# A change to a kernel

A Trainium2 kernel in raw Bass. Each change is traced through the code before it is run; then its result is given, and at the end why.

## The inputs

The reference program's inputs, by name, type and shape:

~~~text
L0_attn_x: float32 [2, 1024, 256]
L0_attn_wq: float32 [256, 256]
L0_attn_wk: float32 [256, 256]
L0_attn_wv: float32 [256, 256]
L0_attn_wo: float32 [256, 256]
L0_attn_fq1_w: float32 [16, 16]
L0_attn_fq1_b: float32 [16]
L0_attn_fq2_w: float32 [16, 16]
L0_attn_fq2_b: float32 [16]
L0_attn_fk1_w: float32 [16, 16]
L0_attn_fk1_b: float32 [16]
L0_attn_fk2_w: float32 [16, 16]
L0_attn_fk2_b: float32 [16]
L0_attn_norm_w: float32 [16]
L0_ffn_ln1_w: float32 [256]
L0_ffn_wq: float32 [256, 2048]
L0_ffn_wk: float32 [256, 512]
L0_ffn_wv: float32 [256, 512]
L0_ffn_wo: float32 [2048, 256]
L0_ffn_ln2_w: float32 [256]
L0_ffn_gate_w: float32 [256, 8]
L0_ffn_w1: float32 [8, 256, 1024]
L0_ffn_w2: float32 [8, 1024, 256]
L0_ffn_w3: float32 [8, 256, 1024]
~~~

## The kernel

This version passes the check below. Parts that the changes do not touch are left out, as marked.

~~~python
from contextlib import ExitStack
import concourse.bass as bass
from concourse import mybir
F32 = mybir.dt.float32
F32R = mybir.dt.float32r
BF16 = mybir.dt.bfloat16
U32 = mybir.dt.uint32
ALU = mybir.AluOpType
ACT = mybir.ActivationFunctionType
AX = mybir.AxisListType
P = 128
D = 256
KB = D // P
BATCH, SEQ = 2, 1024
NT = BATCH * SEQ // P
# ... lines 16 to 18 left out
NH, NKV, DH = 32, 8, 64
G = NH // NKV
E, F = 8, 1024
FB = F // P
TOPK = 2
UR = 3
FIRST = 9
FULL, MIXED = 24, 3
NS = FIRST + FULL + MIXED
UNIT = P // 2
LOADS = FULL + 2 * MIXED
RUN = LOADS // UR
FOUND = FULL + 3 * MIXED
PLAN = ["F"] * 7 + (["M"] + ["F"] * 6) * 2 + ["M"] + ["F"] * 5
AGAIN = 4
SETTLED = NS - AGAIN
# ... lines 35 to 42 left out
ROWS = 4
# ... lines 44 to 46 left out
STEP_ITEM = ["H0", "H1", "H2", "V2", "F0", "F1", "F2", "V1"]
def item_of(t):
    n, ct = divmod(t, TB)
    kind, i = STEP_ITEM[ct]
# ... lines 51 to 70 left out
def expert_slots():
    slots, fulls, load, mixed = [((x,), x % UR * (FIRST // UR) + x // UR) for x in range(FIRST)], [0] * UR, FIRST, 0
    for kind in PLAN:
# ... lines 74 to 82 left out
SLOTS = expert_slots()
UNIT_OF_LOAD = {x - FIRST: 2 * (column - FIRST) + side for loads, column in SLOTS[FIRST:] for side, x in enumerate(loads)}
UNIT_RUNS = sum(i < UR or UNIT_OF_LOAD[i] != UNIT_OF_LOAD[i - UR] + 2 for i in range(LOADS))
ADDED = [0]
# ... lines 87 to 90 left out
def build(nc, a, out):
    ctx = ExitStack()
    with ctx:
        def sb(name, shape, dt=F32):
            return ctx.enter_context(nc.sbuf_tensor(name, shape, dt))
# ... lines 96 to 113 left out
        def S(name):
            if name not in sems:
                sems[name] = ctx.enter_context(nc.semaphore(name))
            return sems[name]
        bank = [ctx.enter_context(nc.psum_tensor(f"bank{i}", [P, 512], F32)) for i in range(4)]
        wide = ctx.enter_context(nc.psum_tensor("wide", [P, 4, 512], F32))
        x_all = sb("x_all", [P, NT, D])
        acc = sb("acc", [P, NT, D])
# ... lines 122 to 194 left out
        vt = sb("vt", [P, 2, TB, DH])
# ... lines 196 to 236 left out
        full = sb("full", [P, 2, E, NT])
# ... lines 238 to 251 left out
        prod = sb("prod", [P, TOPK, BATCH, E, TB])
# ... lines 253 to 258 left out
        slotei = sb("slotei", [1, FIRST + LOADS], mybir.dt.int32)
# ... lines 260 to 262 left out
        freshi = sb("freshi", [1, FIRST + LOADS], mybir.dt.int32)
        hundreds = sb("hundreds", [P, 2, NT])
        unitno = sb("unitno", [1, FIRST + LOADS])
        restart = sb("restart", [P, E, TB])
        C = TOPK * NT
# ... lines 268 to 279 left out
        torow = sb("torow", [P, NS + MIXED], U32)
# ... lines 281 to 285 left out
        tileno = sb("tileno", [P, NT], BF16)
        token1 = sb("token1", [P, 1])
        nowhere = sb("nowhere", [P, 1])
        relu = [spare[:, i * 4 * P:(i + 1) * 4 * P] for i in range(2)]
        gated = spare[:, 8 * P:(8 + FB) * P].rearrange("p (f c) -> p f c", f=FB)
        xs_sb = [spare[:, (16 + KB * u) * P:(16 + KB * (u + 1)) * P] for u in range(UR)]
# ... lines 292 to 297 stand in the diff
            def sb_early(name, shape, dt):
                return early.enter_context(nc.sbuf_tensor(name, shape, dt))
            khi = sb_early("khi", [P, 3 * HALF], F32R)
            klo = sb_early("klo", [P, 3 * HALF], F32R)
            qhl = sb_early("qhl", [P, G, 3 * HALF], F32R)
        gturn = sb("gturn", [P, FB, P])
# ... lines 304 to 308 left out
        wpart = sb("wpart", [P, FOUND])
        shifted = sb("shifted", [P, MIXED])
        wshifted = sb("wshifted", [P, MIXED])
        passed = sb("passed", [1, LOADS, 2 * E])
# ... lines 313 to 318 stand in the diff
        last_rstd = sb("last_rstd", [P, AGAIN])
        y_sb = [sb(f"y_sb{u}", [P, D]) for u in range(UR)]
        first_hT = spare[:, 0:KB * TB * P].rearrange("p (k n) -> p k n", k=KB)
        first_places = wq_g[:].rearrange("p i k n -> p (i k n)").bitcast(BF16).rearrange("p (c x) -> p c x", c=TOPK * TB)
# ... lines 323 to 329 left out
        def _(sp):
            for n, w in enumerate(("wq", "wk", "wv", "wo")):
                sp.dma_start(wnat[:, n], a[f"L0_attn_{w}"].rearrange("(k p) d -> p k d", p=P)).then_inc(S("wnat_loaded"), 16)
            for t, w in ((ln1, "ln1_w"), (ln2, "ln2_w")):
                for k in range(KB):
                    sp.dma_start(t[:, k:k + 1], a[f"L0_ffn_{w}"][k * P:(k + 1) * P].rearrange("(e o) -> e o", o=1)).then_inc(S("ln_loaded"), 16)
            sp.dma_start(gate[:], a["L0_ffn_gate_w"].rearrange("(k p) e -> p k e", p=P)).then_inc(S("ln_loaded"), 16)
# ... lines 337 to 340 left out
            def load_group(g):
                sp.dma_start(wq_g[:, g % 2], wq_v[:, :, g * (G * DH):(g + 1) * (G * DH)]).then_inc(S(f"w_loaded{g % 2}"), 16)
                sp.dma_start(wkv_g[:, g % 2, :, 0:DH], wk_v[:, :, g * DH:(g + 1) * DH]).then_inc(S(f"w_loaded{g % 2}"), 16)
                sp.dma_start(wkv_g[:, g % 2, :, DH:2 * DH], wv_v[:, :, g * DH:(g + 1) * DH]).then_inc(S(f"w_loaded{g % 2}"), 16)
            load_group(0)
            load_group(1)
            sp.wait_ge(S("ao_psum"), TB)
            for u in range(2):
                for g in range(NKV):
# ... lines 350 to 355 stand in the diff
            w1_v = a["L0_ffn_w1"].rearrange("e (k p) f -> p e k f", p=P)
            w3_v = a["L0_ffn_w3"].rearrange("e (k p) f -> p e k f", p=P)
            w2_v = a["L0_ffn_w2"].rearrange("e (f p) d -> p e f d", p=P)
            h_v = hbuf[0:NT * P].rearrange("(t p) d -> p t d", p=P)
            t_v = tbuf.rearrange("(t p) d -> p t d", p=P)
            sp.wait_ge(S("acc_done"), BATCH * NKV * TB - TB)
            sp.dma_start(h_v[:, 0:TB], acc[:, 0:TB]).then_inc(S("h_stored"), 16)
            def store_rows(i):
                sp.wait_ge(S("t_ready"), i + 1)
                rows = rT_all[:, i % 2, i // 2 * SEQ:(i // 2 + 1) * SEQ].rearrange("p (t c) -> p t c", t=4)
                sp.dma_start(t_v[:, i * 4:(i + 1) * 4], rows).then_inc(S("t_stored"), 16)
            def load_w1(u, e, fresh):
                sp.dma_start(w1_e[u], w1_v[:, bass.ds(e, 1)].rearrange("p o k f -> p (o k) f"), cond=fresh != 0).then_inc(S(f"w1_loaded{u}"), 16)
            def load_w3(u, e, fresh):
                sp.dma_start(w3_e[u], w3_v[:, bass.ds(e, 1)].rearrange("p o k f -> p (o k) f"), cond=fresh != 0).then_inc(S(f"w3_loaded{u}"), 16)
            def load_w2(u, e, fresh):
                sp.dma_start(w2_e[u], w2_v[:, bass.ds(e, 1)].rearrange("p o f d -> p (o f) d"), cond=fresh != 0).then_inc(S(f"w2_loaded{u}"), 16)
            store_rows(0)
            store_rows(1)
            sp.wait_ge(S("slots_known"), 1)
            for load in range(FIRST):
                u = load % UR
                slot = u * (FIRST // UR) + load // UR
                e = sp.value_load(slotei[0:1, slot:slot + 1], min_val=0, max_val=E - 1)
                fresh = sp.value_load(freshi[0:1, slot:slot + 1], min_val=0, max_val=1)
                if load == 0:
                    sp.wait_ge(S("pT_psum"), blocks_before(TILES - 1))
                if load == 2:
                    sp.wait_ge(S("o2_psum"), TILES)
                if load >= UR:
                    sp.wait_ge(S(f"load_used{u}"), load // UR)
                load_w1(u, e, fresh)
                if load == 1:
                    sp.wait_ge(S("o2_psum"), TILES - 1)
                load_w3(u, e, fresh)
                if load == 0:
                    sp.wait_ge(S("pT_psum"), blocks_before(TILES))
                load_w2(u, e, fresh)
                if load == 2:
                    sp.wait_ge(S("acc_done"), BATCH * NKV * TB)
                    sp.dma_start(h_v[:, TB:NT], acc[:, TB:NT]).then_inc(S("h_stored"), 16)
                if load == 7:
# ... lines 398 to 404 stand in the diff
                    e = sp.value_load(slotei[0:1, bass.ds(slot, 1)], min_val=0, max_val=E - 1)
                    fresh = sp.value_load(freshi[0:1, bass.ds(slot, 1)], min_val=0, max_val=1)
# ... lines 407 to 415 stand in the diff
        def _(gp):
            nc.gpsimd.memset(ident[:], 0.0).then_inc(S("constants_ready"), 1)
            nc.gpsimd.memset(tri[:], 1.0).then_inc(S("constants_ready"), 1)
# ... lines 419 to 423 left out
            nc.gpsimd.iota(hundreds[:, 0], [[P, NT]], base=0, channel_multiplier=0,
                           allow_small_or_imprecise_dtypes=True).then_inc(S("constants_ready"), 1)
            nc.gpsimd.iota(hundreds[:, 1], [[P, NT]], base=UNIT, channel_multiplier=0,
# ... lines 427 to 431 left out
            nc.gpsimd.iota(tileno[:], [[1, NT]], base=0, channel_multiplier=0,
                           allow_small_or_imprecise_dtypes=True).then_inc(S("constants_ready"), 1)
            nc.gpsimd.iota(token1[:], [[0, 1]], base=1, channel_multiplier=1,
                           allow_small_or_imprecise_dtypes=True).then_inc(S("constants_ready"), 1)
            nc.gpsimd.iota(nowhere[:], [[0, 1]], base=NT * P + 1, channel_multiplier=1,
                           allow_small_or_imprecise_dtypes=True).then_inc(S("constants_ready"), 1)
# ... lines 438 to 443 stand in the diff
                                    pattern=[[-1, P]], channel_multiplier=1).then_inc(S("constants_ready"), 1)
            nc.gpsimd.affine_select(out=tri[:], in_=tri[:], compare_op=ALU.is_ge, fill=0.0, base=0,
                                    pattern=[[1, P]], channel_multiplier=-1).then_inc(S("constants_ready"), 1)
# ... lines 447 to 450 left out
            nc.gpsimd.memset(starts[:, FIRST:FIRST + LOADS:RUN], 1.0).then_inc(S("constants_ready"), 1)
            gp.wait_ge(S("constants_ready"), 23)
            nc.gpsimd.affine_select(out=headmask[:], in_=headmask[:], compare_op=ALU.is_ge, fill=0.0, base=DK - 1,
                                    pattern=[[DK, HB]], channel_multiplier=-1).then_inc(S("constants_ready"), 1)
            nc.gpsimd.tensor_copy(rep[:], ident[0:DK, 0:DK].rearrange("p (o e) -> p o e", o=1).to_broadcast([DK, HB, DK])).then_inc(S("constants_ready"), 1)
            nc.gpsimd.memset(vp[:], 0.0).then_inc(S("constants_ready"), 1)
            nc.gpsimd.memset(state[:], 0.0).then_inc(S("constants_ready"), 1)
            gp.wait_ge(S("constants_ready"), NCONST - 3)
            nc.gpsimd.tensor_scalar(bd[:], headmask[:].rearrange("p (h o) -> p h o", o=1).to_broadcast([P, HB, DK]), 1.0 / DK, None, ALU.mult).then_inc(S("constants_ready"), 1)
            nc.gpsimd.tensor_tensor(rowpairs[:], headmask[:, 0:2 * HR], headmask[:, 2 * HR:4 * HR], ALU.add).then_inc(S("constants_ready"), 1)
            gp.wait_ge(S("constants_ready"), NCONST - 1)
# ... lines 462 to 464 left out
            for u in range(UR):
                at = 0
                while at < RUN:
                    first = UNIT_OF_LOAD[at * UR + u]
                    run = 1
                    while at + run < RUN and UNIT_OF_LOAD[(at + run) * UR + u] == first + 2 * run:
                        run += 1
                    nc.gpsimd.iota(unitno[:, FIRST + u * RUN + at:FIRST + u * RUN + at + run], [[2, run]], base=first, channel_multiplier=0,
                                   allow_small_or_imprecise_dtypes=True).then_inc(S("constants_ready"), 1)
                    at += run
            def power(i, n, dst, src, asked, given):
                gp.wait_ge(S(asked), i + 1)
                nc.gpsimd.tensor_tensor(dst, src, neghalf[:].to_broadcast([P, n]), ALU.pow).then_inc(S(given), 1)
            def x_power(part):
                gp.wait_ge(S("ve_x"), part + 1)
                dst = x_part(hrstd, part)
                nc.gpsimd.tensor_tensor(dst, x_part(hve, part), neghalf[:].rearrange("p (o t) -> p o t", o=1).to_broadcast(dst.shape), ALU.pow).then_inc(S("rstd_x"), 1)
            x_power(0)
            def pair_step(s):
                front, mid, back = s < TB, 1 <= s <= TB, 2 <= s <= TB + 1
                if back:
                    power(s - 2, BATCH, rstds["ao"], ves["ao"], "ve_ao", "rstd_ao")
                    gp.wait_ge(S("aon_ready"), s - 1)
                    xb = x_pairs(x_all, s - 2)
                    nc.gpsimd.tensor_tensor(xb, xb, aon, ALU.add).then_inc(S("x1_ready"), 1)
                if mid and s < TB:
                    gp.wait_ge(S("o_psum"), s)
                    gp.wait_ge(S("kvt_ready"), s)
                    nc.gpsimd.tensor_tensor(state, state, kvt, ALU.add).then_inc(S("state_ready"), 1)
                if front:
                    gp.wait_ge(S("qT_ready"), s + 1)
                    if s:
                        gp.wait_ge(S("scores1"), 2 * s - 1)
                    nc.gpsimd.tensor_tensor(qx[:, 0].rearrange("p b h c -> p h b c"), qT[:, 0].rearrange("p (o b) c -> p o b c", o=1).to_broadcast([P, HR, BATCH, P]),
                                            rowmask[:].rearrange("p (h o q) -> p h o q", o=1, q=1).to_broadcast([P, HR, BATCH, P]), ALU.mult).then_inc(S("qx0_ready"), 1)
# ... lines 500 to 504 left out
            def double(n, half):
                i = n * 2 + half
                cols = slice(place_in_half(n, half), place_in_half(n, half) + HALF)
                gp.wait_ge(S("khi_ready"), i + 1)
                if i:
                    gp.wait_ge(S("k_doubled"), i)
                nc.gpsimd.tensor_copy(khi[DH:P, cols], khi[0:DH, cols]).then_inc(S("khi_doubled"), 1)
                gp.wait_ge(S("khi_doubled"), i + 1)
                gp.wait_ge(S("klo_ready"), i + 1)
                nc.gpsimd.tensor_copy(klo[DH:P, cols], klo[0:DH, cols]).then_inc(S("k_doubled"), 1)
            for s in range(TB + 2):
                pair_step(s)
                if s == TB - 1:
                    gp.wait_ge(S("v_psum"), TB)
                    nc.gpsimd.memset(causal, 0.0).then_inc(S("causal_ready"), 1)
                    gp.wait_ge(S("causal_ready"), 1)
                    nc.gpsimd.affine_select(out=causal[:, SEQ - P:SEQ], in_=causal[:, SEQ - P:SEQ], compare_op=ALU.is_ge, fill=MASKED, base=0,
                                            pattern=[[-1, P]], channel_multiplier=1).then_inc(S("causal_ready"), 1)
                if s == TB:
                    gp.wait_ge(S("rstd_y"), TB - 1)
                    double(0, 0)
                    gp.wait_ge(S("k_doubled"), 1)
# ... lines 527 to 530 left out
            gp.wait_ge(S("k_doubled"), 2 * NSEQ)
            power(0, TB, hrstd[:, 0:TB], hve[:, 0:TB], "ve_h", "rstd_h")
            def gather(e):
                u, slot = e % UR, SLOTS[e][1]
# ... lines 535 to 546 stand in the diff
                gather(e)
            gp.wait_ge(S("rows_ready"), 2)
            gp.wait_ge(S("h_stored"), 32)
            for e in range(NS):
                u = e % UR
                parts, slot = SLOTS[e]
                if e == 2:
                    power(1, TB, hrstd[:, TB:NT], hve[:, TB:NT], "ve_h", "rstd_h")
                if e + UR == FIRST:
                    gp.wait_ge(S("t_stored"), 16 * 4)
                    gp.wait_ge(S("rows_ready"), 3)
                if e + UR < NS:
                    gp.wait_ge(S("sT_psum"), e + 1)
                    gather(e + UR)
                if e == FIRST:
                    gp.wait_ge(S("rows_ready"), 4)
# ... lines 563 to 583 stand in the diff
                    if e:
                        gp.wait_ge(S("added"), ADDED[e] + 16 * side)
                    nc.gpsimd.indirect_dma_start(out=hbuf, out_offset=bass.IndirectOffsetOnAxis(ap=torow[:, column:column + 1], axis=0),
                                                 in_=y_sb[u][:], in_offset=None, compute_op=ALU.add).then_inc(S("added"), 16)
            gp.wait_ge(S("stored"), 16 * (NT // 2))
            for i in range(AGAIN):
                column = SLOTS[SETTLED + i][1]
                gp.wait_ge(S("final_ready"), i + 1)
                if i:
                    gp.wait_ge(S("final_stored"), 16 * i)
                nc.gpsimd.indirect_dma_start(out=out.rearrange("b s d -> (b s) d"), out_offset=bass.IndirectOffsetOnAxis(ap=torow[:, column:column + 1], axis=0),
                                             in_=hrow[i][:], in_offset=None, bounds_check=NT * P - 1, oob_is_err=False, compute_op=ALU.bypass).then_inc(S("final_stored"), 16)
            gp.wait_ge(S("final_stored"), 16 * AGAIN)
        @block.scalar
        def _(act):
            x_tiles = x_all[:].rearrange("p (b t) d -> p b t d", b=BATCH)
# ... lines 600 to 620 left out
            def evacuate_features():
                for n in range(4):
                    act.wait_ge(S("wfeat_psum"), n + 1)
                    nc.scalar.copy(wfeat[:, n], wide[:, n, :].rearrange("p (k d) -> p k d", k=KB)).then_inc(S("wfeat_ready"), 1)
            def whole(x):
                return x.rearrange("p k b c -> p (k b c)")
            def normal_x(s):
# ... lines 628 to 630 left out
                xt, nmrs, stds = x_pairs(x_all, s), x_pairs_of(xnmr, s), x_pairs_of(hrstd, s)
# ... lines 632 to 634 left out
            def pair_step(s):
# ... lines 636 to 691 left out
                if back:
                    tile = x_pairs(acc, s - 2)
                    act.wait_ge(S("y_ready"), s - 1)
# ... lines 695 to 741 left out
            def evacuate_rows(i):
                act.wait_ge(S("hT_psum"), i + 1)
                nc.scalar.copy(hT_part(2 * i, 2), bank_of(f"rows{i}").rearrange("p (k c) -> p k c", k=KB)).then_inc(S("hT0_ready"), 1)
# ... lines 745 to 796 left out
            def root(q):
                cols = slice(4 * q, 4 * q + 4)
                act.wait_ge(S("mean_f"), q + 1)
                nc.scalar.activation(hve[:, cols], hmean[:, cols, 1], ACT.Sqrt, bias=eps[:, 0:1]).then_inc(S("std_f"), 1)
            def root_of(i):
                act.wait_ge(S("mean_f"), 4 + i + 1)
                nc.scalar.activation(last_std[:, i:i + 1], last_mean[:, i, 1:2], ACT.Sqrt, bias=eps[:, 0:1]).then_inc(S("std_f"), 1)
            def normal_h(q):
                act.wait_ge(S("nmr_ready"), q + 1)
                for i in range(4 * q, 4 * q + 4):
                    ins = nc.scalar.activation(acc[:, i], acc[:, i], ACT.Identity, scale=hrstd[:, i:i + 1], bias=nmr[:, i:i + 1])
                    if i % 2:
                        ins.then_inc(S("fn_ready"), 1)
            evacuate_slot(0, 1)
            for e in range(NS):
                u = e % UR
                parts, slot = SLOTS[e]
                for half in range(2):
                    act.wait_ge(S("up_psum"), e * 2 + half + 1)
# ... lines 816 to 845 stand in the diff
                if e == 0 or e == FIRST:
                    act.wait_ge(S("weights_known"), 1 if e == 0 else 2)
                if e >= UR:
                    act.wait_ge(S("added"), ADDED[e - UR + 1])
                nc.scalar.activation(y_sb[u][:], bank[u][:, 0:D], ACT.Copy, scale=wrow[:, slot:slot + 1]).then_inc(S(f"y_ready{u}"), 1)
# ... lines 851 to 855 left out
                        scale_row(TB + (e - 3) * 4 + i)
                if e == 4:
                    exponent_of_second(1)
# ... lines 859 to 864 stand in the diff
        def _(v):
            def tiles_of(part):
                return [i for i in range(NT) if (i % TB > 0) == part]
            def x_statistics(part, tiles, loaded):
                v.wait_ge(S(loaded), 16 * BATCH)
                for i in tiles:
                    ins = nc.vector.bn_stats(stf[:, i], x_all[:, i])
# ... lines 872 to 889 left out
            for n in range(4):
                ins = nc.vector.tensor_tensor(fdiagT[:, n], bank[0][:, n * DK:(n + 1) * DK].rearrange("p (o e) -> p o e", o=1).to_broadcast([P, HB, DK]),
                                              headmask[:].rearrange("p (h o) -> p h o", o=1).to_broadcast([P, HB, DK]), ALU.mult)
# ... lines 893 to 907 left out
            def mask(s, half):
                k, jj = half // 2, half % 2
                v.wait_ge(S("scores1"), 2 * s + k + 1)
                nc.vector.tensor_tensor(sm[:, k, 2 * jj:2 * jj + 2].rearrange("p j b h c -> p (j b h) c"),
                                        wide[:, 2 * jj:2 * jj + 2].rearrange("p a (h c) -> p (a h) c", c=P),
                                        tri[:].rearrange("p (o c) -> p o c", o=1).to_broadcast([P, HB, P]), ALU.mult).then_inc(S("sm_ready"), 1)
            def pair_step(s):
# ... lines 915 to 962 left out
                if back:
# ... lines 964 to 966 left out
                    ins.then_inc(S("y_ready"), 1)
# ... lines 968 to 974 left out
                if back:
                    v.wait_ge(S("yss_ready"), i)
                    nc.vector.tensor_scalar(ves["y"], ysum[:], 1.0 / D, EPS, ALU.mult, ALU.add).then_inc(S("ve_y"), 1)
# ... lines 978 to 990 left out
            def low_part(item):
# ... lines 992 to 998 left out
                elif i == 0:
                    v.wait_ge(S("khi_ready"), n * 2 + half + 1)
                    v.wait_ge(S("vT_ready"), n * 2 + half + 1)
                    nc.vector.tensor_tensor(klo[0:DH, at:at + HALF], src[0:DH], khi[0:DH, at:at + HALF].bitcast(F32), ALU.subtract).then_inc(S("klo_ready"), 1)
# ... lines 1003 to 1027 left out
            def step(ins):
                steps[0] += 1
                ins.then_inc(S("router_steps"), 1)
                v.wait_ge(S("router_steps"), steps[0])
            def over_tiles(x):
                return x.rearrange("p (e o) -> p e o", o=1).to_broadcast([P, E, TB])
            def over_all(x):
                return x.rearrange("p (b e o) -> p b e o", b=1, o=1).to_broadcast([P, BATCH, E, TB])
            def over_slots(x, n):
                return x.rearrange("p (c o) -> p c o", o=1).to_broadcast([P, x.shape[1], n])
            def tiles_in(s):
                return slice(s * TB, (s + 1) * TB)
            def take_rows(i):
                v.wait_ge(S("hT_psum"), i + 1)
                nc.vector.tensor_copy(hT_part(2 * i, 2), bank_of(f"rows{i}").rearrange("p (k c) -> p k c", k=KB)).then_inc(S("hT1_ready"), 1)
# ... lines 1043 to 1045 left out
            def mean_square(s):
                v.wait_ge(S("hss_ready"), s + 1)
                nc.vector.tensor_scalar(hve[:, tiles_in(s)], hss[:, tiles_in(s)], 1.0 / D, EPS, ALU.mult, ALU.add).then_inc(S("ve_h"), 1)
# ... lines 1049 to 1056 left out
            def pick_two(s):
                step(nc.vector.tensor_copy(topf[:, tiles_in(s)], topi[:, tiles_in(s), 0:TOPK]))
                for k in range(TOPK):
                    ins = nc.vector.tensor_tensor(pick[:, k, s], over_tiles(experts[:]),
                                                  topf[:, tiles_in(s), k].rearrange("p (o t) -> p o t", o=1).to_broadcast([P, E, TB]), ALU.is_equal)
# ... lines 1062 to 1069 left out
            def rank_all(s):
                step(nc.vector.tensor_tensor(rank[:, s], upto[:, s], ranked[:, 1], ALU.subtract))
                step(nc.vector.tensor_tensor(rank[:, s], rank[:, s], ranked[:, 0], ALU.add))
            def spread_of(s):
                v.wait_ge(S("rstd_h"), s + 1)
                step(nc.vector.tensor_tensor(spread[:, s], top[:, tiles_in(s), 1], top[:, tiles_in(s), 0], ALU.subtract))
                nc.vector.tensor_tensor(spread[:, s], spread[:, s], hrstd[:, tiles_in(s)], ALU.mult).then_inc(S("spread_ready"), 1)
            def shares_of(s):
# ... lines 1078 to 1081 left out
                cs = slice(s * TOPK * TB, (s + 1) * TOPK * TB)
                whole_share = shares[:, s].rearrange("p k t -> p (k t)")
                step(nc.vector.tensor_copy(wsplit[:, 0, cs], whole_share))
                step(nc.vector.tensor_tensor(wrest[:, 0, cs], whole_share, wsplit[:, 0, cs], ALU.subtract))
                step(nc.vector.tensor_copy(wsplit[:, 1, cs], wrest[:, 0, cs]))
# ... lines 1087 to 1094 stand in the diff
                for b in batches:
                    for k in range(TOPK):
                        ins = nc.vector.tensor_reduce(row[:, b, k], prod[:, k, b].rearrange("p e t -> p t e"), AX.X, ALU.add)
                step(ins)
                step(nc.vector.tensor_scalar(row[:, bs], row[:, bs], -1.0, None, ALU.add))
            def split_rows(batches):
                cs = slice(batches[0] * TOPK * TB, (batches[-1] + 1) * TOPK * TB)
                bs = slice(batches[0], batches[-1] + 1)
                step(nc.vector.tensor_copy(rowi[:, bs], row[:, bs]))
                rows = rowi[:, bs].rearrange("p b k t -> p (b k t)")
                nc.vector.tensor_scalar(sloti[:, cs], rows, 7, None, ALU.logical_shift_right)
                step(nc.vector.tensor_scalar(posi[:, cs], rows, P - 1, None, ALU.bitwise_and))
                nc.vector.tensor_copy(posf[:, cs], posi[:, cs])
                step(nc.vector.tensor_copy(slotf[:, cs], sloti[:, cs]))
            def mark_places(i, dst):
                cs = slice(i * TB, (i + 1) * TB)
                nc.vector.tensor_tensor(dst, places[:].rearrange("p (o c) -> p o c", o=1).to_broadcast([P, TB, P]),
                                        over_slots(posf[:, cs], P), ALU.is_equal).then_inc(S("inplace_ready"), 1)
            def mark_slots(slots, values, batches, n):
                cs = slice(0, (batches[-1] + 1) * TOPK * TB)
                count = (batches[-1] + 1) * TOPK * TB
                step(nc.vector.tensor_tensor(slots[:], slotnob[:, 0:n].rearrange("p (o s) -> p o s", o=1).to_broadcast([P, count, n]), over_slots(slotf[:, cs], n), ALU.is_equal))
                nc.vector.tensor_scalar(values[:, :, 1], slots[:], token1[:, 0:1], None, ALU.mult)
                for b in batches:
                    for k in range(TOPK):
                        cs = slice((b * TOPK + k) * TB, (b * TOPK + k + 1) * TB)
# ... lines 1121 to 1126 left out
            def name_slots(ls):
# ... lines 1128 to 1130 left out
                nc.vector.tensor_copy(freshi[:, ls], loads[:, ls])
                nc.vector.tensor_copy(slotei[:, ls], slotm[:, ls]).then_inc(S("slots_known"), 1)
# ... lines 1133 to 1198 left out
            def second_router(e):
# ... lines 1200 to 1276 left out
                if e == 6:
# ... lines 1278 to 1288 left out
                    for rows, columns in ((upper, both), (lower, elsewhere)):
                        nc.vector.tensor_scalar(torow[rows, columns], ones[rows, 0:MIXED], nowhere[rows, 0:1], -1.0, ALU.mult, ALU.add)
                    for rows, columns, source in ((slice(0, P), mine, mine), (lower, both, both), (upper, elsewhere, both)):
                        ins = nc.vector.scalar_tensor_tensor(out=torow[rows, columns], in0=tok1[rows, source], scalar=-1.0, in1=away[rows, source], op0=ALU.add, op1=ALU.add)
# ... lines 1293 to 1297 left out
                if e == 8:
# ... lines 1299 to 1303 left out
                    nc.vector.tensor_copy(wrow[:, mine], wpart[:, 0:FULL])
# ... lines 1305 to 1307 left out
            for t in range(TILES + 2):
# ... lines 1309 to 1325 left out
                if weighing:
                    n, ct = divmod(t - 2, TB)
                    v.wait_ge(S("proj2"), t - 1)
                    at = acc[:, n % BATCH * TB + ct]
                    nc.vector.tensor_tensor(at, bank[2][:, 2 * P:2 * P + D], at, ALU.add).then_inc(S("acc_done"), 1)
# ... lines 1331 to 1333 left out
            def statistics(q):
                tiles = range(4 * q, 4 * q + 4)
                v.wait_ge(S(f"h_loaded{q}"), 16)
                for i in tiles:
                    ins = nc.vector.bn_stats(stf[:, i], acc[:, i])
                step(ins)
                for i in tiles:
                    ins = nc.vector.bn_aggr(hmean[:, i], stf[:, i])
                ins.then_inc(S("mean_f"), 1)
            def scale_of(q):
                cols = slice(4 * q, 4 * q + 4)
                v.wait_ge(S("std_f"), q + 1)
# ... lines 1346 to 1360 stand in the diff
                nc.vector.bn_aggr(last_mean[:, i], last_st[:, i]).then_inc(S("mean_f"), 1)
# ... lines 1362 to 1369 stand in the diff
                for half in range(2):
                    v.wait_ge(S("relu_ready"), e * 2 + half + 1)
# ... lines 1372 to 1402 stand in the diff
        @block.tensor
        def _(pe):
            mm = nc.tensor.matmul
            pe.wait_ge(S("constants_ready"), NCONST)
            pe.wait_ge(S("wnat_loaded"), 64)
            for w, to in ((2, bank[1]), (3, bank[2])):
                for k in range(KB):
                    for f in range(KB):
                        ins = nc.tensor.transpose(to[:, (k * KB + f) * P:(k * KB + f + 1) * P], wnat[:, w, f, k * P:(k + 1) * P], ident[:])
# ... lines 1412 to 1414 left out
            def turn(to, src, given):
                for k in range(KB):
                    for b in range(BATCH):
                        ins = nc.tensor.transpose(to[:, (k * BATCH + b) * P:(k * BATCH + b + 1) * P], src(k, b), ident[:])
# ... lines 1419 to 1425 left out
            for n in range(4):
                if n == 2:
                    turn_xn(0)
                for k in range(KB):
                    for f in range(KB):
                        ins = mm(wide[:, n, (k * KB + f) * P:(k * KB + f + 1) * P], wnat[:, n // 2, f, k * P:(k + 1) * P],
# ... lines 1432 to 1435 left out
            def pair_step(s, front, mid, last):
                def feature(to, n, given):
                    if s == 0:
                        pe.wait_ge(S("wfeat_ready"), n + 1)
                    for f in range(KB):
                        for k in range(KB):
                            ins = mm(to[:, f * BATCH * P:(f + 1) * BATCH * P], wfeat[:, n, k, f * P:(f + 1) * P],
                                     xnT[:, k].rearrange("p b c -> p (b c)"), start=(k == 0), stop=(k == KB - 1))
                    ins.then_inc(S(given), 1)
                def linear_score(k):
# ... lines 1446 to 1448 left out
                    for b in range(BATCH):
                        for j in range(ROWS):
                            rows = slice(j * P // ROWS, (j + 1) * P // ROWS)
                            ins = mm(wide[:, j, b * HR * P:(b + 1) * HR * P], kT[rows, k, b], qx[rows, k, b].rearrange("p h c -> p (h c)"), start=True, stop=True)
# ... lines 1453 to 1556 left out
            def project(item):
                n, i, half = item
                wait_bank(item)
                to = bank_of(item)
# ... lines 1561 to 1618 left out
            def turn_part(t, p):
                for m in third(t, p):
                    wait_bank((t, m))
                    to = bank_of((t, m))
# ... lines 1623 to 1639 left out
            def ranks_of(s, to):
                flat = picked[:, s].rearrange("p e t -> p (e t)")
                mm(to[:, 0:E * TB], tri[:], flat, start=True, stop=True)
                mm(to[:, E * TB:2 * E * TB], ones[:], flat, start=True, stop=True).then_inc(S("ranks_psum"), 1)
# ... lines 1644 to 1651 left out
            def route(what):
                wait_bank(what)
                to = bank_of(what)
# ... lines 1655 to 1720 left out
            def route_second(e):
# ... lines 1722 to 1727 left out
                if e < 2:
                    for x in range(2):
                        to = bank[(e + 1 + x) % UR]
# ... lines 1731 to 1749 left out
                if e == 8:
                    pe.wait_ge(S("router_steps"), reached["worth_shares1"])
                    pe.wait_ge(S("y_ready0"), 3)
                    find(1, free, worth, slice(2, 5), FOUND)
# ... lines 1754 to 1759 left out
            def full_slot(e, load):
                u, w = e % UR, load % UR
                for half in range(2):
                    for at, weights, loaded, name in ((0, w1_e[w], "w1_loaded", "up_psum"), (2, w3_e[w], "w3_loaded", "gate_psum")):
                        if half == 0:
                            pe.wait_ge(S(f"{loaded}{w}"), 16 * (load // UR + 1))
                        for f in range(4):
                            for k in range(KB):
                                ins = mm(wide[:, at + half, f * P:(f + 1) * P], weights[:, k, (half * 4 + f) * P:(half * 4 + f + 1) * P], sT[u][:, k],
# ... lines 1769 to 1772 left out
                if e >= UR:
                    pe.wait_ge(S(f"y_ready{u}"), e // UR)
                for f in range(FB):
                    if f % 4 == 0:
                        pe.wait_ge(S("gated_ready"), e * 2 + f // 4 + 1)
                    ins = mm(bank[u][:, 0:D], gated[:, f], w2_e[w][:, f], start=(f == 0), stop=(f == FB - 1))
                ins.then_inc(S(f"load_used{w}"), 1)
            def mixed_slot(e, loads, turned):
                u = e % UR
                def both(at, half, weights, name):
                    for k in range(KB):
                        for side, load in enumerate(loads):
                            rows = slice(side * UNIT, (side + 1) * UNIT)
                            ins = mm(wide[rows, at + half, :], sT[u][:, k, rows], weights[load % UR][:, k, half * 4 * P:(half + 1) * 4 * P],
                                     start=(k == 0), stop=(k == KB - 1))
                    ins.then_inc(S(name), 1)
                def turn_gated(half):
                    pe.wait_ge(S("gated_ready"), e * 2 + half + 1)
                    for f in range(4):
                        ins = nc.tensor.transpose(wide[:, half, f * P:(f + 1) * P], gated_tok[:, (half * 4 + f) * P:(half * 4 + f + 1) * P], ident[:])
                    ins.then_inc(S("gturn_psum"), 1)
                def down(half):
                    pe.wait_ge(S("gturn_ready"), turned + half + 1)
                    for f in range(half * 4, half * 4 + 4):
                        for side, load in enumerate(loads):
                            rows = slice(side * UNIT, (side + 1) * UNIT)
                            ins = mm(bank[u][rows, 0:D], gturn[:, f, rows], w2_e[load % UR][:, f], start=(f == 0), stop=(f == FB - 1))
                            if f == FB - 1:
                                ins.then_inc(S(f"load_used{load % UR}"), 1)
# ... lines 1802 to 1804 left out
                for load in loads:
                    pe.wait_ge(S(f"w3_loaded{load % UR}"), 16 * (load // UR + 1))
                both(2, 0, w3_e, "gate_psum")
                both(0, 1, w1_e, "up_psum")
# ... lines 1809 to 1819 stand in the diff
                pe.wait_ge(S("sT_ready"), e + 1)
                if e:
                    pe.wait_ge(S("gated_ready"), e * 2)
                if len(loads) == 1:
                    full_slot(e, loads[0])
                else:
                    mixed_slot(e, loads, 2 * (column - FIRST - FULL))
# ... lines 1827 to 1829 left out
def kernel(**inputs):
# ... lines 1831 to 1835 left out
    for name in _INS:
        x = _np.ascontiguousarray(inputs[name])
        arrays[f"in_{name}"] = x
        aps[name] = nc.dram_tensor(f"in_{name}", x.shape, mybir.dt.from_np(x.dtype), kind="ExternalInput").ap()
    out = nc.dram_tensor("out_0", (BATCH, SEQ, D), F32, kind="ExternalOutput").ap()
# ... lines 1841 to 1843 left out
~~~

## The check

Each version is built for the chip and then run in the instruction-level simulator with its race detector on. The run must end, and the outputs must be finite and agree with the reference within bounds. A version can fail by a data race, a semaphore race, a deadlock, NaN or inf, wrong values, a read of memory that it has not written, or a refusal by the build. The simulator fills memory that was never written with NaN and refuses most reads of bytes that still belong to an earlier tile.

## Change 1, to the kernel above

~~~diff
--- before.py
+++ after.py
@@ -292,6 +292,7 @@
         sT = [spare[:, (24 + KB * u) * P:(24 + KB * (u + 1)) * P].rearrange("p (k c) -> p k c", k=KB) for u in range(UR)]
         gated_tok = spare[:, 8 * P:(8 + FB) * P]
         tbuf = nc.dram_tensor("tbuf", (NT * P, D), F32, kind="Internal").ap()
+        ybuf = nc.dram_tensor("ybuf", (NT * P + P, D), F32, kind="Internal").ap()
         xbuf = nc.dram_tensor("xbuf", (NT * P, D), F32, kind="Internal").ap()
         hbuf = nc.dram_tensor("hbuf", (NT * P + P, D), F32, kind="Internal").ap()
         with ExitStack() as early:
@@ -313,6 +314,7 @@
         nmr = sb("nmr", [P, NT])
         hrow = [sb(f"hrow{i}", [P, D]) for i in range(AGAIN)]
         xrow = [sb(f"xrow{i}", [P, D]) for i in range(AGAIN)]
+        yrow = [vt[:].rearrange("p a b c -> p (a b c)")[:, i * D:(i + 1) * D] for i in range(AGAIN)]
         last_st = sb("last_st", [P, AGAIN, 6])
         last_mean = sb("last_mean", [P, AGAIN, 2])
         last_std = sb("last_std", [P, AGAIN])
@@ -350,6 +352,9 @@
                     sp.dma_start(wo2[u * DH:(u + 1) * DH, g], wo_v[u][:, g]).then_inc(S("wo2_loaded"), 16)
             sp.wait_ge(S("x1_ready"), TB)
             sp.dma_start(xbuf.rearrange("(t p) d -> p t d", p=P), x_all[:]).then_inc(S("x_stored"), 16)
+            sp.wait_ge(S("y_cleared"), 1)
+            for i in range(NT + 1):
+                sp.dma_start(ybuf[i * P:(i + 1) * P], prod[:].rearrange("p k b e t -> p (k b e t)")).then_inc(S("y_cleared"), 16)
             for g in range(2, NKV):
                 sp.wait_ge(S("projected"), 6 * BATCH * (g - 1))
                 load_group(g)
@@ -398,7 +403,15 @@
                     store_rows(2)
                     store_rows(3)
             sp.wait_ge(S("slots_known"), 2)
-            with sp.Fori(0, RUN) as it:
+            def load_last(u):
+                slot = FIRST + u * RUN + RUN - 1
+                sp.wait_ge(S(f"load_used{u}"), RUN - 1 + FIRST // UR)
+                e = sp.value_load(slotei[0:1, slot:slot + 1], min_val=0, max_val=E - 1)
+                fresh = sp.value_load(freshi[0:1, slot:slot + 1], min_val=0, max_val=1)
+                load_w1(u, e, fresh)
+                load_w3(u, e, fresh)
+                load_w2(u, e, fresh)
+            with sp.Fori(0, RUN - 1) as it:
                 for u in range(UR):
                     sp.wait_ge(S(f"load_used{u}"), it + FIRST // UR)
                     slot = it + (FIRST + u * RUN)
@@ -407,9 +420,16 @@
                     load_w1(u, e, fresh)
                     load_w3(u, e, fresh)
                     load_w2(u, e, fresh)
+            for u in range(UR - 1):
+                load_last(u)
+            sp.wait_ge(S("added"), ADDED[SETTLED])
+            for q in range(4):
+                tiles = slice(q * (NT // 4), (q + 1) * (NT // 4))
+                sp.dma_start(acc[:, tiles], h_v[:, tiles]).then_inc(S(f"h_loaded{q}"), 16)
+            load_last(UR - 1)
             out_v = out.rearrange("b (t p) d -> p (b t) d", p=P)
             for q in range(NT // 2):
-                sp.wait_ge(S("out_ready"), q + 1)
+                sp.wait_ge(S("fn_low" if q % 2 == 0 else "fn_high"), q // 2 + 1)
                 sp.dma_start(out_v[:, 2 * q:2 * q + 2], x_all[:, 2 * q:2 * q + 2]).then_inc(S("stored"), 16)
             sp.wait_ge(S("stored"), 16 * (NT // 2))
         @block.gpsimd
@@ -438,6 +458,7 @@
             nc.gpsimd.memset(ones[:], 1.0).then_inc(S("constants_ready"), 1)
             nc.gpsimd.memset(restart[:], 1.0).then_inc(S("constants_ready"), 1)
             nc.gpsimd.memset(change[:], 0.0).then_inc(S("constants_ready"), 1)
+            nc.gpsimd.memset(prod[:], 0.0).then_inc(S("y_cleared"), 1)
             nc.gpsimd.memset(starts[:], 0.0).then_inc(S("constants_ready"), 1)
             gp.wait_ge(S("constants_ready"), 17)
             nc.gpsimd.affine_select(out=ident[:], in_=ident[:], compare_op=ALU.not_equal, fill=1.0, base=0,
@@ -535,12 +556,12 @@
                 nc.gpsimd.indirect_dma_start(out=xs_sb[u], out_offset=None, in_=tbuf[0:TB * P] if e < FIRST else tbuf,
                                              in_offset=bass.IndirectOffsetOnAxis(ap=fromrow[:, slot:slot + 1], axis=0)).then_inc(S(f"xs_loaded{u}"), 16)
             def gather_rows(to, rows, column, name):
-                nc.gpsimd.indirect_dma_start(out=to[:], out_offset=None, in_=rows,
+                nc.gpsimd.indirect_dma_start(out=to, out_offset=None, in_=rows,
                                              in_offset=bass.IndirectOffsetOnAxis(ap=fromrow[:, column:column + 1], axis=0)).then_inc(S(name), 16)
             def finish(q):
-                for i in (2 * q, 2 * q + 1):
-                    gp.wait_ge(S("fn_ready"), i + 1)
-                    nc.gpsimd.tensor_tensor(x_all[:, 2 * i:2 * i + 2], x_all[:, 2 * i:2 * i + 2], acc[:, 2 * i:2 * i + 2], ALU.add).then_inc(S("out_ready"), 1)
+                gp.wait_ge(S("fn_ready"), 2 * q + 1)
+                tiles = slice(4 * q, 4 * q + 2)
+                nc.gpsimd.tensor_tensor(x_all[:, tiles], x_all[:, tiles], acc[:, tiles], ALU.add).then_inc(S("fn_low"), 1)
             gp.wait_ge(S("t_stored"), 16 * 2)
             gp.wait_ge(S("rows_ready"), 1)
             for e in range(UR):
@@ -563,21 +584,29 @@
                 if e == SETTLED - 4:
                     gp.wait_ge(S("x_stored"), 16)
                     for i in range(AGAIN):
-                        gather_rows(xrow[i], xbuf, SLOTS[SETTLED + i][1], "x_rows")
-                if e >= SETTLED:
-                    gp.wait_ge(S("added"), ADDED[e])
-                    gather_rows(hrow[e - SETTLED], hbuf[0:NT * P], slot, "h_rows")
+                        gather_rows(xrow[i][:], xbuf, SLOTS[SETTLED + i][1], "kept_rows")
                 if e == SETTLED:
-                    for q in range(4):
-                        gp.wait_ge(S(f"h_loaded{q}"), 16)
-                if e == SETTLED + 2:
-                    finish(0)
+                    gp.wait_ge(S("added"), ADDED[SETTLED])
+                    for i in range(AGAIN):
+                        gather_rows(hrow[i][:], hbuf[0:NT * P], SLOTS[SETTLED + i][1], "kept_rows")
+                    gp.wait_ge(S("y_cleared"), 1 + 16 * (NT + 1))
                 if e == NS - 1:
-                    for q in range(1, 4):
-                        finish(q)
+                    gp.wait_ge(S("extra_rows"), 16 * (AGAIN - 1))
+                    gather_rows(yrow[AGAIN - 1], ybuf[0:NT * P], slot, "extra_rows")
                     continue
                 if e >= SETTLED:
-                    gp.wait_ge(S("h_rows"), 16 * (e - SETTLED + 1))
+                    i = e - SETTLED
+                    gp.wait_ge(S(f"y_ready{u}"), e // UR + 1)
+                    if i:
+                        gp.wait_ge(S("extra_rows"), 16 * i)
+                    nc.gpsimd.indirect_dma_start(out=ybuf, out_offset=bass.IndirectOffsetOnAxis(ap=torow[:, slot:slot + 1], axis=0),
+                                                 in_=y_sb[u][:], in_offset=None, compute_op=ALU.add).then_inc(S("extra_added"), 16)
+                    gp.wait_ge(S("extra_added"), 16 * (i + 1))
+                    gather_rows(yrow[i], ybuf[0:NT * P], slot, "extra_rows")
+                    if e == SETTLED + 1:
+                        for q in range(4):
+                            finish(q)
+                    continue
                 gp.wait_ge(S(f"y_ready{u}"), e // UR + 1)
                 for side in range(len(parts)):
                     column = slot + MIXED if side else slot
@@ -816,30 +845,20 @@
                     if e:
                         act.wait_ge(S("gated_ready"), e * 2)
                     nc.scalar.activation(relu[half], wide[:, half, :], ACT.Relu).then_inc(S("relu_ready"), 1)
-                    if (e, half) == (SETTLED + 1, 0):
+                    if (e, half) == (SETTLED + 1, 1):
                         root(0)
                     if (e, half) == (SETTLED + 2, 0):
-                        normal_h(0)
+                        normal_h(1)
                     if (e, half) == (SETTLED + 2, 1):
-                        root(2)
-                        normal_h(1)
+                        root(3)
+                        normal_h(2)
                     if (e, half) == (SETTLED + 3, 0):
-                        root_of(0)
-                        normal_h(2)
-                    if (e, half) == (SETTLED + 3, 1):
-                        normal_h(3)
                         root_of(1)
                 if e + 1 < NS:
                     evacuate_slot((u + 1) % UR, e + 2)
-                if e == SETTLED:
-                    act.wait_ge(S("added"), ADDED[SETTLED])
-                    for q in range(4):
-                        tiles = slice(4 * q, 4 * q + 4)
-                        act.dma_start(acc[:, tiles], hbuf[0:NT * P].rearrange("(t p) d -> p t d", p=P)[:, tiles]).then_inc(S(f"h_loaded{q}"), 16)
-                if e == SETTLED + 1:
-                    root(1)
                 if e == SETTLED + 2:
-                    root(3)
+                    root_of(0)
+                    normal_h(3)
                 if e == NS - 1:
                     continue
                 act.wait_ge(S(f"load_used{parts[-1] % UR}"), parts[-1] // UR + 1)
@@ -859,6 +878,10 @@
                 if e == SETTLED - 1:
                     nc.scalar.activation(gsum[:, 0:1], eps[:], ACT.Sqrt).then_inc(S("table_loaded"), 1)
                     act.wait_ge(S("table_loaded"), 3)
+                if e == SETTLED + 1:
+                    root(1)
+                    normal_h(0)
+                    root(2)
             root_of(2)
             root_of(3)
         @block.vector
@@ -1087,8 +1110,9 @@
                 step(nc.vector.tensor_tensor(wrest[:, 1, cs], wrest[:, 0, cs], wsplit[:, 1, cs], ALU.subtract))
                 step(nc.vector.tensor_copy(wsplit[:, 2, cs], wrest[:, 1, cs]))
             def rows_of(batches):
-                n = len(batches)
                 bs = slice(batches[0], batches[-1] + 1)
+                if batches == [0]:
+                    v.wait_ge(S("y_cleared"), 1 + 16 * (NT + 1))
                 for k in range(TOPK):
                     ins = nc.vector.tensor_tensor(prod[:, k, bs], pick[:, k, bs], place[:, bs], ALU.mult)
                 step(ins)
@@ -1346,15 +1370,19 @@
                 step(nc.vector.reciprocal(hrstd[:, cols], hve[:, cols]))
                 nc.vector.scalar_tensor_tensor(out=nmr[:, cols], in0=hmean[:, cols, 0], scalar=-1.0, in1=hrstd[:, cols],
                                                op0=ALU.mult, op1=ALU.mult).then_inc(S("nmr_ready"), 1)
+            def finish_high(q):
+                v.wait_ge(S("fn_ready"), 2 * q + 2)
+                tiles = slice(4 * q + 2, 4 * q + 4)
+                nc.vector.tensor_tensor(x_all[:, tiles], x_all[:, tiles], acc[:, tiles], ALU.add).then_inc(S("fn_high"), 1)
             def complete(i):
                 e = SETTLED + i
                 (load,), slot = SLOTS[e]
                 u = e % UR
-                v.wait_ge(S("h_rows"), 16 * (i + 1))
-                if i < AGAIN - 1:
-                    v.wait_ge(S(f"y_ready{u}"), e // UR + 1)
-                    step(nc.vector.tensor_tensor(hrow[i][:], hrow[i][:], y_sb[u][:], ALU.add))
-                else:
+                if i == 0:
+                    v.wait_ge(S("kept_rows"), 16 * 2 * AGAIN)
+                v.wait_ge(S("extra_rows"), 16 * (i + 1))
+                step(nc.vector.tensor_tensor(hrow[i][:], hrow[i][:], yrow[i], ALU.add))
+                if i == AGAIN - 1:
                     v.wait_ge(S(f"load_used{load % UR}"), load // UR + 1)
                     step(nc.vector.scalar_tensor_tensor(out=hrow[i][:], in0=bank[u][:, 0:D], scalar=wrow[:, slot:slot + 1], in1=hrow[i][:], op0=ALU.mult, op1=ALU.add))
                 step(nc.vector.bn_stats(last_st[:, i], hrow[i][:]))
@@ -1362,8 +1390,8 @@
             def settle(i):
                 v.wait_ge(S("std_f"), 4 + i + 1)
                 step(nc.vector.reciprocal(last_rstd[:, i:i + 1], last_std[:, i:i + 1]))
-                step(nc.vector.tensor_scalar(hrow[i][:], hrow[i][:], last_mean[:, i, 0:1], last_rstd[:, i:i + 1], ALU.subtract, ALU.mult))
-                v.wait_ge(S("x_rows"), 16 * AGAIN)
+                step(nc.vector.scalar_tensor_tensor(out=hrow[i][:], in0=hrow[i][:], scalar=last_mean[:, i, 0:1], in1=last_rstd[:, i:i + 1].to_broadcast([P, D]),
+                                                    op0=ALU.subtract, op1=ALU.mult))
                 nc.vector.tensor_tensor(hrow[i][:], hrow[i][:], xrow[i][:], ALU.add).then_inc(S("final_ready"), 1)
             for e in range(NS):
                 mixed = len(SLOTS[e][0]) == 2
@@ -1372,31 +1400,33 @@
                     v.wait_ge(S("gate_psum"), e * 2 + half + 1)
                     nc.vector.tensor_tensor(gated_tok[:, half * 4 * P:(half + 1) * 4 * P], wide[:, 2 + half, :], relu[half],
                                             ALU.mult).then_inc(S("gated_ready"), 1)
-                    if mixed:
-                        turned = 2 * (SLOTS[e][1] - FIRST - FULL) + half + 1
-                        v.wait_ge(S("gturn_psum"), turned)
-                        nc.vector.tensor_copy(gturn[:, half * 4:half * 4 + 4].rearrange("p f c -> p (f c)"), wide[:, half, :]).then_inc(S("gturn_ready"), 1)
                     if half == 0 and e == SETTLED + 1:
-                        statistics(1)
+                        statistics(0)
                     if half == 0 and e == SETTLED + 2:
-                        scale_of(1)
+                        scale_of(2)
                         statistics(3)
+                        complete(0)
                     if half == 0 and e == SETTLED + 3:
-                        complete(1)
-                        settle(0)
+                        finish_high(1)
+                        finish_high(2)
+                        settle(1)
+                for half in range(2 if mixed else 0):
+                    v.wait_ge(S("gturn_psum"), 2 * (SLOTS[e][1] - FIRST - FULL) + half + 1)
+                    nc.vector.tensor_copy(gturn[:, half * 4:half * 4 + 4].rearrange("p f c -> p (f c)"), wide[:, half, :]).then_inc(S("gturn_ready"), 1)
                 second_router(e)
-                if e == SETTLED:
-                    statistics(0)
                 if e == SETTLED + 1:
                     scale_of(0)
+                    statistics(1)
                     statistics(2)
+                    scale_of(1)
                 if e == SETTLED + 2:
-                    scale_of(2)
                     scale_of(3)
-                    complete(0)
+                    finish_high(0)
+                    complete(1)
+                    settle(0)
                 if e == SETTLED + 3:
+                    finish_high(3)
                     complete(2)
-                    settle(1)
                     settle(2)
                     complete(3)
                     settle(3)
@@ -1809,11 +1839,11 @@
                 both(2, 1, w3_e, "gate_psum")
                 turn_gated(0)
                 turn_next(e)
+                turn_gated(1)
                 for load in loads:
                     pe.wait_ge(S(f"w2_loaded{load % UR}"), 16 * (load // UR + 1))
                 pe.wait_ge(S(f"y_ready{u}"), e // UR)
                 down(0)
-                turn_gated(1)
                 down(1)
             for e in range(NS):
                 loads, column = SLOTS[e]
~~~

### Trace

1. The hunks, in order.
- DRAM `ybuf`, (NT*P+P, D), is added.
- `yrow[i]` becomes an alias of `vt`, columns i*256 to (i+1)*256.
- SP: after `x1_ready`, a wait on `y_cleared` and 17 DMAs of `prod` into `ybuf`.
- SP: `Fori` shortened to RUN-1, `load_last(u)` for the rest, the reload of `acc` from `h_v` moved here from ACT, output waits on `fn_low`/`fn_high`.
- Pool: memset of `prod`. `finish` does half the tiles. `kept_rows`, `extra_added` and `extra_rows` replace `x_rows`, `h_rows` and late `hbuf` adds.
- ACT: `root`, `root_of`, `normal_h` moved.
- Vector: `rows_of` waits, `finish_high`, `complete`, `settle` and their places change; the `gturn` copies follow both gated halves.
- PE: `turn_gated(1)` before the w2 wait and `down(0)`.

2. Sizes. `vt` is [P, 2, TB, DH]; NT = 16 and BATCH = 2 give TB = 8, so 2*8*64 = 1024 = 4*256 fp32 and four `yrow` fit exactly. `prod` is 2*2*8*8 = 256 = D. `ybuf` has 17*128 rows and the loop `range(NT + 1)` covers all of them, the `nowhere` rows included. SBUF does not grow.

3. `y_cleared`. Can a wait be met by the wrong increment? The memset gives 1. SP waits for 1 before it issues any DMA, so only the memset can meet that. The 17 DMAs bring it to 273; Vector and Pool both wait for 1+16*17 = 273, the full total. The Trainium skill's DMA page says only the full count of a shared semaphore proves that all data landed, and that is the count used.

4. Is `prod` overwritten while being the zero source? Vector's printed writer is `rows_of`; it waits when `batches == [0]`. The calls are in left-out lines, so the argument form cannot be seen; the function indexes `batches` as a sequence and no printed call contradicts a list. SP reaches these DMAs after `x1_ready`, independent of the router, so the wait is satisfiable.

5. Load numbers. LOADS = 30, RUN = 10. PLAN puts the last M at e = 30 with loads 32 and 33; then e = 31..35 use 34..38. SETTLED = 32. The loop's waits are 3 to 11; `load_last` waits for 9+3 = 12. Load 36 (u=0) reuses load 33's buffer, whose use at e = 30 is load_used0's twelfth increment. Loads 37 and 38 wait for loads 34 and 35, used at e = 31 and 32. Slots FIRST+u*10+9 are what iteration 9 read.

6. Does the `acc` wait before `load_last(2)` deadlock? It needs `ADDED[32]`, the adds through e = 31, which need load 34 only. Load 38 serves e = 35. No cycle.

7. Moving the reload off ACT: is `acc` still in use? Its store to `h_v` is ordered by Pool's `h_stored` 32 wait before the first add, hence before `ADDED[32]`. `normal_h` and `statistics` come after `h_loaded`. Pool's old waits on `h_loaded` kept later adds off `hbuf`; those adds now go to `ybuf`, so nothing writes `hbuf` during the reload.

8. Pool's tail. e=28 issues four x gathers, e=32 four h gathers after `ADDED[32]`: `kept_rows` ends at 128 and Vector waits for 16*2*4 = 128. For i = 0: add, wait `extra_added` 16, gather. For i = 1: wait `extra_rows` 16 before adding, so the earlier gather has finished reading. For i = 2: 32. At e = 35: wait 48, gather. One DMA is outstanding on each of these semaphores at a time. The accumulating DMAs never overlap another access to `ybuf`, as the DMA page requires.

9. Is the value right? `yrow[0..2]` contain their own slot's addition, and `complete` no longer adds `y_sb`. `yrow[3]` is gathered without slot 35's own contribution, and `complete(3)` adds it from `bank[u]`. A token in slots 32 and 33 is written partially first, then whole; `final_stored` waits order the scatters. Each sum is counted once.

10. `y_sb` reuse. e = 34 writes `y_sb[1]` after `ADDED[32]`, covering slot 31; e = 32 and 33 wait for 30 and 31 slots. e = 35 writes none. No WAR gap.

11. Run order at e = 33. Vector: gated half 0, `statistics(0)`; ACT after relu half 1: `root(0)` (mean_f 1). Vector end: `scale_of(0)` on std_f 1, `statistics(1)`, `statistics(2)`, `scale_of(1)` on std_f 2. ACT end: `root(1)` on mean_f 2, `normal_h(0)` on nmr_ready 1, `root(2)` on mean_f 3. Each is produced earlier in the other's stream.

12. e = 34. Vector half 0: `scale_of(2)` (std_f 3), `statistics(3)` (mean_f becomes 4), `complete(0)` (5), needing extra_rows 16 from Pool e = 32. ACT: `normal_h(1)` on nmr 2, `root(3)` on 4, `normal_h(2)` on 3, then `root_of(0)` on mean_f 5, `normal_h(3)` on nmr 4. Vector end: `scale_of(3)` on std_f 4, `finish_high(0)`, `complete(1)` on extra_rows 32, `settle(0)` on std_f 5. Pool issues that 32 before entering `finish`, whose last wait, fn_ready 7, needs `scale_of(3)`, which precedes `complete(1)`. It closes without a circle.

13. e = 35. ACT `root_of(1)` on mean_f 6; Vector `settle(1)` on std_f 6. Then `finish_high(3)` on 8, `complete(2)` on 48 from Pool e = 34, `settle(2)` on std_f 7 by `root_of(2)` after ACT's loop, and `complete(3)` on 64. All counters rise in index order.

14. Output. `normal_h(q)` raises fn_ready twice; `finish(q)` waits 2q+1 for tiles 4q, 4q+1 and `finish_high(q)` 2q+2 for the other two. SP's even q takes `fn_low`, odd `fn_high`, matching tiles 2q. Pool scatters into `out` only after `stored` 128.

15. Mixed slot. PE now fills `wide` bank 1 with `turn_gated(1)`, after gated_ready e*2+2, so the relu and product of half 1 are over. Vector may then copy bank 0: another bank, no collision. Vector's second product no longer waits for PE's turn, and `down(1)` still waits for the second `gturn_ready` before the next slot reuses `wide`.

16. Operands. `scalar_tensor_tensor` takes a [P,1] scalar, two SBUF tensors and a zero-step broadcast, the form `neghalf[:].to_broadcast([P, n])` already takes as an AP; all start at partition 0. The x rows are covered by `complete(0)`'s 128 wait, before the first `settle`.

17. `yrow` over `vt`: the last attention reads are on left-out lines. The gathers begin at e = 32, behind y_ready of that slot, which PE reaches after the attention matmuls in its own program order.

18. Forecast: no fault appears. The riskiest new access is the shared `prod` zero source, closed by `v.wait_ge(S("y_cleared"), 1 + 16 * (NT + 1))`, with the unseen call form as the remaining doubt. The change should pass.

Verdict before the run: it passes the check (chance of passing: 83 in 100).

### Result

The version passed the check. It also gave the right result on a Trainium2 chip.

## Why change 1 passed

A near version failed with a data race:

~~~text
RaceCondition: Single-core race (core 0)
WRITE(qhl) without proper synchronization with prior op READ(xrow0) that updates y_cleared to 273, but this WRITE only waited on y_cleared >= 0. The prior op is SDMA packets on HWDGE queue of SP (qSPDynamicHW) engines 0,1,2,3,4,5,6,7,8,9,10,11,12,13,14,15 (#48 on engine 0).
Prior Instruction I-103 :  SP DMACopy out=[dt.float32@ybuf_set+524288:[[256, 128], [1, 256]]] in=[dt.float32@xrow0_set:[[256, 128], [1, 256]]] queue=qSPDynamicHW mode=Copy oob_is_err=True cce_op=AluOpType.bypass single_packet=False ant_dge_precooked=True  update:S[y_cleared]+=16
[cut]
~~~

From that version to this one (the hunks that bear on the fault; 3 others are left out):

~~~diff
--- before.py
+++ after.py
@@ -355,5 +355,5 @@
             sp.wait_ge(S("y_cleared"), 1)
             for i in range(NT + 1):
-                sp.dma_start(ybuf[i * P:(i + 1) * P], xrow[0][:]).then_inc(S("y_cleared"), 16)
+                sp.dma_start(ybuf[i * P:(i + 1) * P], prod[:].rearrange("p k b e t -> p (k b e t)")).then_inc(S("y_cleared"), 16)
             for g in range(2, NKV):
                 sp.wait_ge(S("projected"), 6 * BATCH * (g - 1))
@@ -459,5 +459,5 @@
             nc.gpsimd.memset(restart[:], 1.0).then_inc(S("constants_ready"), 1)
             nc.gpsimd.memset(change[:], 0.0).then_inc(S("constants_ready"), 1)
-            nc.gpsimd.memset(xrow[0][:], 0.0).then_inc(S("y_cleared"), 1)
+            nc.gpsimd.memset(prod[:], 0.0).then_inc(S("y_cleared"), 1)
             nc.gpsimd.memset(starts[:], 0.0).then_inc(S("constants_ready"), 1)
             gp.wait_ge(S("constants_ready"), 17)
@@ -1110,6 +1111,7 @@
                 step(nc.vector.tensor_copy(wsplit[:, 2, cs], wrest[:, 1, cs]))
             def rows_of(batches):
-                n = len(batches)
                 bs = slice(batches[0], batches[-1] + 1)
+                if batches == [0]:
+                    v.wait_ge(S("y_cleared"), 1 + 16 * (NT + 1))
                 for k in range(TOPK):
                     ins = nc.vector.tensor_tensor(prod[:, k, bs], pick[:, k, bs], place[:, bs], ALU.mult)
~~~

Riskiest was clearing `ybuf`: 17 SP DMAs read one zeroed tile in flight while other engines compute. The source is now `prod`, allocated by `sb` before the block `with ExitStack() as early:`. Its first printed overwrite, in `rows_of`, follows `v.wait_ge(S("y_cleared"), 1 + 16 * (NT + 1))`: 1 + 16*17 = 273, every DMA landed.

The near version cleared from `xrow[0]`. `qhl` comes from `sb_early`; `xrow` is allocated after that block, so it likely reuses the freed bytes; no address is printed. The message agrees: WRITE(qhl) against SP's READ(xrow0), instruction I-103, which updates `y_cleared` to 273, while the write waited only for `y_cleared >= 0`. I-103's output offset 524288 is 16*128*256, the last of the 17 blocks.

The change moves both the memset and the DMA source to `prod` and adds the wait. The rule comes from the message (an unordered write after a read) and the Trainium skill's DMA page: only the full count shows all data landed. Three other hunks differ between the two versions and are not shown; the race in the message is between `qhl` and `xrow0` only.

The trace in hindsight. The forecast was right. Steps 3, 4 and 18 decided it: 273 is the full count, and the `rows_of` wait guards `prod`.

Step 8 is false in "One DMA is outstanding on each of these semaphores at a time": its list includes `kept_rows`, where four gathers are issued back to back at e = 28 and four more at e = 32. The wait for 16*2*4 = 128, the full total, closes that.

Step 4 rested on the unseen call form of `rows_of`, and step 17 on unseen readers of `vt`. The pass under the race detector settles both for this version.

The other counts hold on recount: loads 34 to 38 for e = 31 to 35, waits 3 to 11 then 12, and `stored` 128.

To carry over. When a tile serves as an early scratch source for DMAs, check whether its bytes are shared with a tile from a closed allocation scope, and that the next writer of those bytes waits for the DMAs' full semaphore count.
